# Semaphore accounting reworked: exact per-quad gather totals, and starting credits for list decoding and the dense fallback

A Trainium2 kernel in raw Bass, reviewed for correctness before it was run.

## The reference

~~~python
import numpy as np
import jax
import jax.numpy as jnp
def _softmax(x, axis=-1):
    return jax.nn.softmax(x, axis=axis)
def _gelu(x):
    return jax.nn.gelu(x, approximate=True)
def _silu(x):
    return jax.nn.silu(x)
def _sigmoid(x):
    return jax.nn.sigmoid(x)
def _layernorm(x, axis=-1, eps=1e-05):
    m = jnp.mean(x, axis=axis, keepdims=True)
    v = jnp.var(x, axis=axis, keepdims=True)
    return (x - m) / jnp.sqrt(v + eps)
def _scatter_add(tgt, idx, src, axis=0):
    return tgt.at[idx].add(src)
def _segment_sum(src, seg, n):
    return jax.ops.segment_sum(src, seg, n)
kernel_name = 'mk_adj_preln_d4_adj_r2_b240e2'
def setup_inputs(seed: int=0):
    np.random.seed(seed)
    _w = jnp.asarray
    def _rec_inputs():
        import jax
        import jax.numpy as jnp
        _gk = jax.random.key(seed)
        x = 0.0002279 + 0.9999 * jax.random.normal(jax.random.fold_in(_gk, 1), (8192, 128), jnp.float32)
        _a = jax.random.bernoulli(jax.random.fold_in(_gk, 2), 0.000488281, (8192, 8192))
        adj = _a.astype(jnp.int32)
        return (x, adj)
    x, adj = _rec_inputs()
    def _L0_gnn_setup():
        import jax, jax.numpy as jnp
        import numpy as np
        N = 4096
        IN_F = 128
        OUT_F = 128
        ALPHA = 0.2
        NEG_FILL = -9000000000000000.0
        key = jax.random.key(seed)
        k_adj, k_h, k_w, k_a = jax.random.split(key, 4)
        adj = jax.random.randint(k_adj, (N, N), 0, 2, dtype=jnp.int32)
        h = jax.random.normal(k_h, (N, IN_F), dtype=jnp.float32)
        W = jax.random.normal(k_w, (IN_F, OUT_F), dtype=jnp.float32) * (2.0 / (IN_F + OUT_F)) ** 0.5
        a = jax.random.normal(k_a, (2 * OUT_F, 1), dtype=jnp.float32) * (2.0 / (2 * OUT_F + 1)) ** 0.5
        return {'adj': adj, 'h': h, 'W': W, 'a': a}
    _L0_gnn_all = _L0_gnn_setup()
    _L0_gnn_in = {k: v for k, v in _L0_gnn_all.items() if k in ('W', 'a')}
    del _L0_gnn_all
    def _L1_gnn_setup():
        import jax, jax.numpy as jnp
        import numpy as np
        N = 4096
        IN = 128
        OUT = 128
        THR = 0.0001
        ALPHA = 0.2
        NEG = -1000000000.0
        key = jax.random.key(seed)
        k1, k2, k3, k4 = jax.random.split(key, 4)
        inp = jax.random.normal(k1, (N, IN), jnp.float32)
        W = jax.random.normal(k2, (IN, OUT), jnp.float32) * (1.414 * np.sqrt(2.0 / (IN + OUT)))
        a = jax.random.normal(k3, (2 * OUT, 1), jnp.float32) * (1.414 * np.sqrt(2.0 / (2 * OUT + 1)))
        adj = jax.random.randint(k4, (N, N), 0, 2, jnp.int32)
        return {'input': inp, 'W': W, 'a': a, 'adj': adj, 'M': N}
    _L1_gnn_all = _L1_gnn_setup()
    _L1_gnn_in = {k: v for k, v in _L1_gnn_all.items() if k in ('W', 'a')}
    del _L1_gnn_all
    def _L2_gnn_setup():
        import jax, jax.numpy as jnp
        import numpy as np
        NEG_INF = -9000000000000000.0
        ALPHA = 0.2
        key = jax.random.key(seed)
        k1, k2, k3, k4 = jax.random.split(key, 4)
        N, F_IN, H, D = (4096, 128, 4, 32)
        h = jax.random.normal(k1, (N, F_IN), dtype=jnp.float32)
        adj = jax.random.randint(k2, (N, N), 0, 2, dtype=jnp.int32)
        W = jax.random.normal(k3, (F_IN, H * D), dtype=jnp.float32) * (1.0 / np.sqrt(F_IN))
        a = jax.random.normal(k4, (1, H, 2 * D), dtype=jnp.float32)
        return {'h': h, 'adj': adj, 'W': W, 'a': a}
    _L2_gnn_all = _L2_gnn_setup()
    _L2_gnn_in = {k: v for k, v in _L2_gnn_all.items() if k in ('W', 'a')}
    del _L2_gnn_all
    def _L3_gnn_setup():
        import jax, jax.numpy as jnp
        import numpy as np
        N = 4096
        D_IN = 128
        D_OUT = 128
        ALPHA = 0.2
        NEG = -9000000000000000.0
        key = jax.random.key(seed)
        k1, k2, k3, k4 = jax.random.split(key, 4)
        input = jax.random.normal(k1, (N, D_IN), dtype=jnp.float32)
        adj = jax.random.randint(k2, (N, N), 0, 2, dtype=jnp.int32)
        lim_w = 1.414 * np.sqrt(6.0 / (D_IN + D_OUT))
        W = jax.random.uniform(k3, (D_IN, D_OUT), jnp.float32, -lim_w, lim_w)
        lim_a = 1.414 * np.sqrt(6.0 / (2 * D_OUT + 1))
        a = jax.random.uniform(k4, (2 * D_OUT, 1), jnp.float32, -lim_a, lim_a)
        return {'input': input, 'adj': adj, 'W': W, 'a': a}
    _L3_gnn_all = _L3_gnn_setup()
    _L3_gnn_in = {k: v for k, v in _L3_gnn_all.items() if k in ('W', 'a')}
    del _L3_gnn_all
    return {'x': x, 'adj': adj, 'L0_gnn_W': _L0_gnn_in['W'], 'L0_gnn_a': _L0_gnn_in['a'], 'L1_gnn_W': _L1_gnn_in['W'], 'L1_gnn_a': _L1_gnn_in['a'], 'L2_gnn_W': _L2_gnn_in['W'], 'L2_gnn_a': _L2_gnn_in['a'], 'L3_gnn_W': _L3_gnn_in['W'], 'L3_gnn_a': _L3_gnn_in['a']}
def reference(x, adj, L0_gnn_W, L0_gnn_a, L1_gnn_W, L1_gnn_a, L2_gnn_W, L2_gnn_a, L3_gnn_W, L3_gnn_a):
    import jax
    import jax.numpy as jnp
    def _L0_gnn_ref(adj, h, W, a):
        import jax, jax.numpy as jnp
        import numpy as np
        N = 4096
        IN_F = 128
        OUT_F = 128
        ALPHA = 0.2
        NEG_FILL = -9000000000000000.0
        Wh = h @ W
        Wh1 = Wh @ a[:OUT_F, :]
        Wh2 = Wh @ a[OUT_F:, :]
        e = jax.nn.leaky_relu(Wh1 + Wh2.T, ALPHA)
        attention = jnp.where(adj > 0, e, jnp.float32(NEG_FILL))
        attention = jax.nn.softmax(attention, axis=1)
        h_prime = attention @ Wh
        return jax.nn.elu(h_prime)
    def _L1_gnn_ref(input, W, a, adj, M):
        import jax, jax.numpy as jnp
        import numpy as np
        N = 4096
        IN = 128
        OUT = 128
        THR = 0.0001
        ALPHA = 0.2
        NEG = -1000000000.0
        h = input @ W
        a_src = a[:OUT, 0]
        a_dst = a[OUT:, 0]
        e = jax.nn.leaky_relu((h[:M] @ a_src)[:, None] + (h @ a_dst)[None, :], negative_slope=ALPHA)
        valid = (adj[:M] > 0) & (h.sum(axis=1) != 0)[None, :]
        att = jax.nn.softmax(jnp.where(valid, e, NEG), axis=1)
        att = jnp.where(valid, att, 0.0)
        L = valid.sum(axis=1).astype(h.dtype)
        top = att.max(axis=1)
        attention = jnp.where(att >= THR, att, 0.0) * L[:, None]
        attention = jnp.where((top > THR)[:, None], attention, 0.0)
        h_prime = attention @ h
        return jax.nn.elu(h[:M] + h_prime)
    def _L2_gnn_ref(h, adj, W, a):
        import jax, jax.numpy as jnp
        import numpy as np
        NEG_INF = -9000000000000000.0
        ALPHA = 0.2
        N = h.shape[0]
        H = a.shape[1]
        D = a.shape[2] // 2
        Wh = (h @ W).reshape(N, H, D)
        a_src = a[0, :, :D]
        a_dst = a[0, :, D:]
        s_src = jnp.einsum('nhd,hd->nh', Wh, a_src)
        s_dst = jnp.einsum('nhd,hd->nh', Wh, a_dst)
        e = s_src[:, None, :] + s_dst[None, :, :]
        e = jnp.where(e >= 0, e, ALPHA * e)
        e = jnp.where(adj[:, :, None] > 0, e, NEG_INF)
        attention = jax.nn.softmax(e, axis=1)
        h_prime = jnp.einsum('ijh,jhd->ihd', attention, Wh)
        return jax.nn.elu(h_prime.reshape(N, H * D))
    def _L3_gnn_ref(input, adj, W, a):
        import jax, jax.numpy as jnp
        import numpy as np
        N = 4096
        D_IN = 128
        D_OUT = 128
        ALPHA = 0.2
        NEG = -9000000000000000.0
        h = input @ W
        a1 = a[:D_OUT, 0]
        a2 = a[D_OUT:, 0]
        e = (h @ a1)[:, None] + (h @ a2)[None, :]
        e = jnp.where(e > 0, e, ALPHA * e)
        e = jnp.where(adj > 0, e, NEG)
        attention = jax.nn.softmax(e, axis=1)
        h_prime = attention @ h
        return jax.nn.elu(h_prime)
    h = jnp.maximum(_layernorm(x, axis=-1), 0.0)
    x = x + _L0_gnn_ref(adj, h, L0_gnn_W, L0_gnn_a)
    h = jnp.maximum(_layernorm(x, axis=-1), 0.0)
    x = x + _L1_gnn_ref(h, L1_gnn_W, L1_gnn_a, adj, 8192)
    h = jnp.maximum(_layernorm(x, axis=-1), 0.0)
    x = x + _L2_gnn_ref(h, adj, L2_gnn_W, L2_gnn_a)
    h = jnp.maximum(_layernorm(x, axis=-1), 0.0)
    x = x + _L3_gnn_ref(h, adj, L3_gnn_W, L3_gnn_a)
    return x
_drawn_inputs = setup_inputs
def setup_inputs(seed=0):
    import zlib
    import numpy as np
    out = dict(_drawn_inputs(seed))
    spreads = {}
    factors = {}
    for name, (base, spread) in spreads.items():
        noise = np.random.default_rng([zlib.crc32(name.encode()), seed]).standard_normal(out[name].shape)
        drawn = base * np.exp(spread * noise) if base else spread * noise
        out[name] = jnp.asarray(drawn.astype(out[name].dtype))
    for name, factor in factors.items():
        out[name] = (out[name] * factor).astype(out[name].dtype)
    return out
~~~

## The kernel before

This version passed the check below.

Parts that the change does not touch are left out, as marked.

~~~python
from contextlib import ExitStack
import concourse.bass as bass
from concourse import mybir
ALU = mybir.AluOpType
ACT = mybir.ActivationFunctionType
AX = mybir.AxisListType
F32 = mybir.dt.float32
BF16 = mybir.dt.bfloat16
U8 = mybir.dt.uint8
U16 = mybir.dt.uint16
U32 = mybir.dt.uint32
I32 = mybir.dt.int32
P = 128
EPS = 1e-5
ALPHA = 0.2
THR = 1e-4
BIG = 2.0 ** 100
FLOOR = -2.0 ** 90
ROUND = 12582912.0
SLOTS = 16
HEADS = [1, 1, 4, 1]
FIRST_QUAD = [16, 9, 8, 8]
QUAD_SLOTS = [7, 6, 6, 5, 5, 5, 4, 4, 4, 3, 3, 3, 2, 2, 1]
QMAX = max(QUAD_SLOTS)
PAIR_RUNS = [(1, 2, 7), (5, 2, 5), (9, 2, 4), (13, 1, 2)]
R_S, R_NL, R_ID, RW = 128, 132, 148, 152
T_T, T_AUX, T_S, TW = 128, 129, 132, 136
def slots_of(quad, j):
    return FIRST_QUAD[j] if quad == 0 else QUAD_SLOTS[quad - 1]
def gat_kernel(nc, x, adj, W0, a0, W1, a1, W2, a2, W3, a3, out):
    N, F = x.shape
    T = N // P
    QUADS = T // 4
    HALF = N // 2
    HP = HALF // 2
    SEG = 512
    SEGS = HP // SEG
    CAND = 2 * SEGS * 8
    NC = SLOTS + 1
    NT = N + 1
    ODD0 = N + 1
    Ws, As = [W0, W1, W2, W3], [a0, a1, a2, a3]
    INST = [(l, h) for l in range(4) for h in range(HEADS[l])]
    rec_d = nc.dram_tensor("records_sorted", (N, RW), F32, kind="Internal").ap()
    tab_d = nc.dram_tensor("tables", (2 * NT, TW), F32, kind="Internal").ap()
    with ExitStack() as ctx:
        def sb(name, shape, dt):
            return ctx.enter_context(nc.sbuf_tensor(name, shape, dt))
        def sem(name):
            return ctx.enter_context(nc.semaphore(name))
        REC = sb("REC", [P, T, RW], F32)
        TBL = sb("TBL", [P, T, TW], F32)
        WA = sb("WA", [P, 4, TW], F32)
        WT = sb("WT", [P, P], F32)
        AV = sb("AV", [P, 4, 8], F32)
        IDN = sb("IDN", [P, P], F32)
        ONE = sb("ONE", [P, P], F32)
        ONEN = sb("ONEN", [P, P], F32)
        ZERO = sb("ZERO", [P, P], F32)
        MEAN = sb("MEAN", [P, F], F32)
        MEANR = sb("MEANR", [1, TW], F32)
        C100 = sb("C100", [P, 1], F32)
        ST = sb("ST", [P, 4, 6], F32)
        MV = sb("MV", [P, 4, 2], F32)
        NM = sb("NM", [P, 4], F32)
        VAR = sb("VAR", [P, T], F32)
        RSTD = sb("RSTD", [P, T], F32)
        NEWT = sb("NEWT", [P, T], F32)
        SEED = sb("SEED", [P, T], I32)
        HN = sb("HN", [P, 4, F], F32)
        HT = sb("HT", [P, 2, F], F32)
        NLU = sb("NLU", [P, T, SLOTS], U32)
        IDU = sb("IDU", [P, T], U32)
        DEGH = sb("DEGH", [P, 2 * T], F32)
        DEG = sb("DEG", [P, T], F32)
        RANKF = sb("RANKF", [P, T], F32)
        RANKU = sb("RANKU", [P, T], U32)
        FLAG = sb("FLAG", [P, 4], F32)
        FLAGI = sb("FLAGI", [P, 1], I32)
        AREA = sb("AREA", [P, 4, HALF], I32)
        AREB = sb("AREB", [P, 8192], F32)
        AREC = sb("AREC", [P, 3712], F32)
# ... lines 83 to 101 left out
        CND = part_c(0, [2, CAND])
        CND2 = part_c(128, [CAND])
        TOP = part_c(192, [4, SLOTS])
        CQ = part_c(256, [4, SLOTS])
        D_R = part_c(320, [4, SLOTS])
        D_T = part_c(384, [4, SLOTS])
        D_ODD = part_c(448, [4, SLOTS])
        D_B = part_c(512, [4, SLOTS])
        D_W = part_c(576, [4, SLOTS])
        D_Q = part_c(640, [4, SLOTS])
# ... lines 112 to 114 left out
        UPPERF = part_c(1024, [P])
        CLS = part(0, [NC, T])
        OH = part(1152, [NC, T])
        OHB = part(2304, [NC, T], BF16)
        TOT = part(2944, [NC, T])
        SC = [part(4096, [NC, T]), part(5248, [NC, T])]
        CT = [part(6400, [NC + 1]), part(6432, [NC + 1])]
        UPPER = part(6464, [P], BF16)
        ONEB = part(6528, [P], BF16)
        CNT = part(6592, [T])
        MIS = part(6656, [T])
        VALID = part(6720, [T, SLOTS])
        DCAP = part(7744, [T])
        G0 = part(0, [4, SLOTS, TW])
        GQ = [part(8704 + b * 4 * QMAX * TW, [4, QMAX, TW]) for b in range(2)]
        PR = AREB[:]
        VB = part_c(0, [T, SLOTS])
        SCO = part_c(1024, [4 * SLOTS * 4])
        PRB = part_c(1280, [4 * SLOTS * 4])
        AUX1 = part_c(1536, [4 * SLOTS])
        AUX2 = part_c(1600, [4 * SLOTS])
        MX = part_c(1664, [16])
        Z = part_c(1680, [16])
        RZ = part_c(1696, [16])
        LCNT = part_c(1712, [4])
        TOPA = part_c(1716, [4])
        HH = part_c(1728, [4, F])
        POS = part_c(2240, [4, F])
        NEG = part_c(2752, [4, F])
        EX = sb("EX", [P, 4, F], F32)
        X_ADJ = part(0, [N], I32)
        X_BIAS = part(0, [N])
        X_E = part(N, [N])
        X_T = AREB[:, 0:N]
        X_TC = part_c(0, [T])
        X_TG = part_c(64, [T])
        X_DIAG = part_c(128, [2, P])
        X_ST = part_c(384, [2, 4 * P])
        X_PT = part_c(1408, [2, 4 * P])
        X_M = part_c(2432, [8])
        X_H = part_c(2440, [F])
        X_E1 = part_c(2568, [F])
        def ps(name):
            return ctx.enter_context(nc.psum_tensor(name, [P, 512], F32))
# ... lines 159 to 168 left out
        wt_copied = sem("wt_copied")
        wa_made = sem("wa_made")
        wa_copied = sem("wa_copied")
        adj_loaded = [sem(f"adj_loaded{b}") for b in range(4)]
        mask_made = sem("mask_made")
        mask_read = sem("mask_read")
        codes_ready = sem("codes_ready")
        codes_taken = sem("codes_taken")
        decoded = sem("decoded")
        lists_read = sem("lists_read")
        moments_made = sem("moments_made")
        hn_made = sem("hn_made")
        ht_psum = sem("ht_psum")
        ht_made = sem("ht_made")
        wh_made = sem("wh_made")
        raw_kept = sem("raw_kept")
        rstd_made = sem("rstd_made")
        tb_made = sem("tb_made")
        mean_made = sem("mean_made")
# ... lines 188 to 197 left out
        lists_ready = sem("lists_ready")
        gathered = [sem("gathered_first"), sem("gathered_odd"), sem("gathered_even")]
        g_free = sem("g_free")
        sc_made = sem("sc_made")
# ... lines 202 to 209 left out
        x_diag = sem("dense_diag_made")
        x_tb = sem("dense_t_spread")
        x_tbc = sem("dense_t_copied")
        x_sc = sem("dense_scores_made")
        x_exp = sem("dense_exp_made")
        x_pr = sem("dense_weights_ready")
        x_stg = sem("dense_block_staged")
        x_tr = sem("dense_transposed")
        x_trc = sem("dense_transposed_copied")
        x_acc = sem("dense_summed")
        x_en = sem("dense_en_made")
        x_ex = sem("dense_ex_made")
        x_out = sem("dense_out_made")
        x_stored = sem("dense_out_stored")
        block = ctx.enter_context(nc.Block())
        FIRST_TOTAL = 16 * sum(FIRST_QUAD)
        QUAD_TOTAL = 16 * 4 * QMAX
        TABLE_DMAS = 16 * (QUADS + 1)
        @block.sync
        def _(sp):
            sp.dma_start(REC[:, :, 0:F], x.rearrange("(t p) f -> p t f", p=P)).then_inc(x_loaded, 16)
            def load_adj(t, h):
                sp.dma_start(AREA[:, h % 4, :], adj[bass.ds(t * P, P), (h % 2) * HALF:(h % 2 + 1) * HALF]
                             ).then_inc(adj_loaded[h % 4], 16)
            for h in range(4):
                load_adj(h // 2, h)
# ... lines 236 to 241 left out
            D = F // 4
# ... lines 243 to 263 left out
            with sp.If(overflow == 0):
                sp.wait_ge(rec_scattered, 16 * T)
                rec_v = rec_d.rearrange("(t p) w -> p t w", p=P)
                sp.dma_start(REC[:, 0:4, :], rec_v[:, 0:4, :]).then_inc(rec_loaded, 16)
                sp.wait_ge(rec_loaded, 16)
                sp.dma_start(REC[:, 4:T, :], rec_v[:, 4:T, :]).then_inc(rec_loaded, 16)
                for l in range(1, 4):
                    with sp.Fori(0, QUADS) as q:
# ... lines 272 to 276 left out
            with sp.Else():
                for inst in range(len(INST)):
                    with sp.Fori(0, T) as t:
                        sp.wait_ge(x_adj_free, inst * T + t + 1)
                        sp.dma_start(X_ADJ, adj[bass.ds(t * P, P), :]).then_inc(x_adj, 16)
                sp.wait_ge(x_out, 1)
                sp.dma_start(out.rearrange("(t p) f -> p t f", p=P), REC[:, :, 0:F]).then_inc(x_stored, 16)
                sp.wait_ge(x_stored, 16)
        @block.gpsimd
        def _(pool):
# ... lines 287 to 298 left out
            def decode(i):
                pool.wait_ge(codes_ready, i + 1)
                pool.nop(nofuse=True)
                g.tensor_scalar(D_R, CQ, 0.5, ROUND, ALU.mult, ALU.add)
                g.tensor_scalar(D_B, CQ, 32768.0, None, ALU.is_ge)
# ... lines 304 to 314 left out
                g.tensor_scalar(D_W, D_W, -1.0, 1.0, ALU.mult, ALU.add)
                pool.drain()
                g.tensor_tensor(D_Q, CQ, D_W, ALU.mult).then_inc(codes_taken, 1)
                pool.drain()
                g.tensor_scalar(D_Q, D_Q, 1.0, ROUND, ALU.mult, ALU.add)
                pool.drain()
                g.tensor_scalar(D_R, D_Q, -ROUND, float(-(ODD0 - 1)), ALU.add, ALU.add)
                g.tensor_scalar(D_T, D_Q, -ROUND, float(-(ODD0 - 2)), ALU.add, ALU.add)
                pool.drain()
                pool.wait_ge(lists_read, i)
                pool.nop(nofuse=True)
                g.tensor_tensor(L32[:, :, 0:SLOTS], D_R, D_ODD, ALU.mult)
                g.tensor_tensor(L32[:, :, SLOTS:], D_T, D_B, ALU.mult).then_inc(decoded, 1)
            with pool.Fori(0, QUADS) as i:
                decode(i)
            def gather_layer(l, last):
                pool.wait_ge(table_stored, TABLE_DMAS * l + 64)
                pool.nop(nofuse=True)
                for q in range(QUADS):
                    if q >= 3:
                        pool.wait_ge(g_free, QUADS * l + (q - 2) + 1)
                        pool.nop(nofuse=True)
                    landed = gathered[0 if q == 0 else 2 - q % 2]
                    for j in range(4):
                        for s in range(slots_of(q, j)):
                            t = 4 * q + j
                            last_slot = q > 0 and s == slots_of(q, j) - 1
                            dst = G0[:, j, s, :] if q == 0 else GQ[(q + 1) % 2][:, j, s, :]
                            pool.indirect_dma_start(
                                dst, None, tab_d, bass.IndirectOffsetOnAxis(ap=NLU[:, t, s:s + 1], axis=0),
                                bounds_check=bound, oob_is_err=False,
                            ).then_inc(landed, 16 * (QMAX - s) if last_slot else 16)
                    if last and q >= 2:
                        scatter_quad(q - 2)
                if last:
                    scatter_quad(QUADS - 2)
                    scatter_quad(QUADS - 1)
            def scatter_quad(q):
                pool.wait_ge(x_final, q + 1)
                for j in range(4):
                    t = 4 * q + j
                    pool.indirect_dma_start(out, bass.IndirectOffsetOnAxis(ap=IDU[:, t:t + 1], axis=0),
                                            REC[:, t, 0:F], None, bounds_check=row_bound, oob_is_err=False,
                                            ).then_inc(out_stored, 16)
            pool.wait_ge(flag_ready, 1)
            overflow = pool.value_load(FLAGI[0:1, 0:1])
            with pool.If(overflow == 0):
                for t in range(T):
                    pool.indirect_dma_start(rec_d, bass.IndirectOffsetOnAxis(ap=RANKU[:, t:t + 1], axis=0),
                                            REC[:, t, :], None, bounds_check=row_bound, oob_is_err=False,
                                            ).then_inc(rec_scattered, 16)
                pool.wait_ge(lists_ready, 1)
                with pool.Fori(0, 3) as l:
                    gather_layer(l, False)
                gather_layer(3, True)
        @block.tensor
        def _(pe):
            pe.wait_ge(w_loaded, 16 * 18)
            pe.wait_ge(iotas, 3)
            for l in range(4):
                nc.tensor.transpose(psT[0][:, 0:P], WA[:, l, 0:F], IDN[:]).then_inc(wt_made, 1)
                pe.wait_ge(wt_copied, l + 1)
                nc.tensor.matmul(psW[0][:, 0:8], WT[:], AV[:, l, :], start=True, stop=True).then_inc(wa_made, 1)
                pe.wait_ge(wa_copied, l + 1)
            def project(l, no, j, kept):
                pe.wait_ge(hn_made, no + 1)
                nc.tensor.transpose(psT[j % 2][:, 0:P], HN[:, j, :], IDN[:]).then_inc(ht_psum, 1)
                pe.wait_ge(ht_made, no + 1)
                if kept is not None:
                    pe.wait_ge(*kept)
                nc.tensor.matmul(psW[j][:, 0:TW], HT[:, j % 2, :], WA[:, l, :], start=True, stop=True
                                 ).then_inc(wh_made, 1)
# ... lines 387 to 389 left out
            def average_quad(l, q):
                for j in range(4):
                    pe.wait_ge(tb_made, T * l + 4 * q + j + 1)
                    nc.tensor.matmul(psM[l % 2][:, 0:F], ONEN[:], TBL[:, 4 * q + j, 0:F],
                                     start=type(q) is int and q == 0 and j == 0,
                                     stop=type(q) is int and q == QUADS - 1 and j == 3,
                                     skip_group_check=True).then_inc(mean_made, 1)
            pe.wait_ge(consts, 1)
            for j in range(4):
                project(0, j, j, None)
            with pe.Fori(1, QUADS) as q:
                for j in range(4):
                    project(0, 4 * q + j, j, (raw_kept, 4 * q + j - 3))
            pe.wait_ge(raw_kept, T)
            pe.wait_ge(onehot_made, 1)
            flat = OHB.rearrange("p c t -> p (c t)")
            n = NC * T
# ... lines 407 to 410 left out
            for i, c in enumerate(range(0, n, 512)):
                w = min(512, n - c)
                nc.tensor.matmul((psT[0], psT[1], psW[0])[i][:, 0:w], UPPER, flat[:, c:c + w], start=True, stop=True
                                 ).then_inc(prefix_made, 1)
            average_quad(0, 0)
            with pe.Fori(1, QUADS - 1) as q:
                average_quad(0, q)
            average_quad(0, QUADS - 1)
            pe.wait_ge(miss_made, 1)
            nc.tensor.matmul(psM[1][:, 0:1], ONE[:], FLAG[:, 0:1], start=True, stop=True).then_inc(flag_summed, 1)
            pe.wait_ge(flag_ready, 1)
            overflow = pe.value_load(FLAGI[0:1, 0:1])
            with pe.If(overflow == 0):
                for l in range(1, 4):
                    project_quad(l, 0)
                    average_quad(l, 0)
                    with pe.Fori(1, QUADS - 1) as q:
                        project_quad(l, q)
                        average_quad(l, q)
                    project_quad(l, QUADS - 1)
                    average_quad(l, QUADS - 1)
            with pe.Else():
                for inst, (l, h) in enumerate(INST):
                    D = F // HEADS[l]
                    with pe.Fori(0, T // 2) as i:
                        for b in range(2):
                            n = inst * T + 2 * i + b
                            pe.wait_ge(x_diag, n + 1)
                            nc.tensor.matmul(psX[b][:, 0:P], ONE[:], X_DIAG[:, b, :], start=True, stop=True
                                             ).then_inc(x_tb, 1)
                            pe.wait_ge(x_tbc, n + 1)
                    with pe.Fori(0, T) as t:
                        no = inst * T + t
                        pe.wait_ge(x_pr, no + 1)
                        nc.tensor.matmul(psM[1][:, 0:D], ZERO[:], ZERO[:, 0:D], start=True, stop=False,
                                         skip_group_check=True)
                        with pe.Fori(0, T // 8) as g:
                            for b in range(2):
                                pe.wait_ge(x_stg, no * (T // 4) + 2 * g + b + 1)
                                for c in range(4):
                                    tr = nc.tensor.transpose(psX[b][:, c * P:(c + 1) * P],
                                                             X_ST[:, b, c * P:(c + 1) * P], IDN[:])
                                tr.then_inc(x_tr, 1)
                                pe.wait_ge(x_trc, no * (T // 4) + 2 * g + b + 1)
                                for c in range(4):
                                    nc.tensor.matmul(psM[1][:, 0:D], X_PT[:, b, c * P:(c + 1) * P],
                                                     TBL[:, 8 * g + 4 * b + c, h * D:(h + 1) * D],
                                                     start=False, stop=False, skip_group_check=True)
                        nc.tensor.matmul(psM[1][:, 0:D], ZERO[:], ZERO[:, 0:D], start=False, stop=True,
                                         skip_group_check=True).then_inc(x_acc, 1)
                    if h == HEADS[l] - 1 and l < 3:
                        project_quad(l + 1, 0)
# ... lines 463 to 469 left out
        def _(act):
# ... lines 471 to 476 left out
            def centre(rows, moments, j):
                act.wait_ge(moments_made, moments)
                a.activation(HN[:, j, :], rows, ACT.Identity, bias=NM[:, j:j + 1]).then_inc(hn_made, 1)
            def rectify(no, j):
                act.wait_ge(ht_psum, no + 1)
                a.activation(HT[:, j % 2, :], psT[j % 2][:, 0:P], ACT.Relu).then_inc(ht_made, 1)
            def keep_raw(t, j):
# ... lines 484 to 539 left out
            with act.If(overflow == 0):
                for l in range(4):
                    def quad(q):
                        exp_negative(l, q)
                        if l < 3:
                            centre_quad(l, q)
                            rectify_quad(l, q)
                        if not (type(q) is int and q == QUADS - 1):
                            exp_scores(l, q + 1, QMAX)
                        if l < 3:
                            keep_quad(l, q)
                    exp_scores(l, 0, SLOTS)
                    quad(0)
                    with act.Fori(1, QUADS - 1) as q:
                        quad(q)
                    quad(QUADS - 1)
            with act.Else():
                for inst, (l, h) in enumerate(INST):
                    D = F // HEADS[l]
                    with act.Fori(0, T // 2) as i:
                        for b in range(2):
                            act.wait_ge(x_tb, inst * T + 2 * i + b + 1)
                            nc.scalar.activation(X_T[:, bass.ds(i * (2 * P) + b * P, P)], psX[b][:, 0:P], ACT.Copy
                                                 ).then_inc(x_tbc, 1)
                    with act.Fori(0, T) as t:
                        no = inst * T + t
                        act.wait_ge(x_sc, no + 1)
                        nc.scalar.activation(X_E, X_E, ACT.Exp, bias=X_M[:, 1:2], accum_out=X_M[:, 2:3]
                                             ).then_inc(x_exp, 1)
                        with act.Fori(0, T // 8) as g:
                            for b in range(2):
                                act.wait_ge(x_tr, no * (T // 4) + 2 * g + b + 1)
                                nc.scalar.activation(X_PT[:, b, :], psX[b][:], ACT.Copy).then_inc(x_trc, 1)
                        act.wait_ge(x_en, no + 1)
                        nc.scalar.activation(X_E1[:, 0:D], X_H[:, 0:D], ACT.Exp).then_inc(x_ex, 1)
                    if h == HEADS[l] - 1 and l < 3:
                        with act.Fori(0, QUADS) as q:
                            centre_quad(l, q)
                            rectify_quad(l, q)
                            keep_quad(l, q)
        def moments(dve, v, q):
            for j in range(4):
                v.bn_stats(ST[:, j, :], REC[:, 4 * q + j, 0:F])
            dve.drain()
            for j in range(4):
# ... lines 585 to 587 left out
            v.tensor_scalar(VAR[:, bass.ds(4 * q, 4)], MV[:, :, 1], EPS, None, ALU.add)
        def seed_bits(v, t, n, step):
            at = bass.ds(t, n)
            if step == 0:
                v.tensor_scalar(SEED[:, 0:n], VAR[:, at].bitcast(I32), 1, None, ALU.arith_shift_right)
            else:
                v.tensor_scalar(RSTD[:, at].bitcast(I32), SEED[:, 0:n], -1.0, float(0x5F3759DF),
                                ALU.mult, ALU.add)
        def newton(v, t, n, step):
            at = bass.ds(t, n)
            y, u = RSTD[:, at], NEWT[:, 0:n]
# ... lines 599 to 613 left out
        def fast(dve, v):
            v.memset(area[:, 0:8704 + 8 * QMAX * TW].bitcast(F32), 0.0)
            def read_lists(t, n):
                at = bass.ds(t, n)
                NL = REC[:, at, R_NL:R_NL + SLOTS]
# ... lines 619 to 628 left out
            def PRV(n):
                return PR[:, 0:n * SLOTS].rearrange("p (t s) -> p t s", s=SLOTS)
            dve.wait_ge(rec_loaded, 16)
            read_lists(0, 4)
# ... lines 633 to 635 left out
            for l in range(4):
                if l > 0:
                    mean_row(dve, v, l)
                scores(dve, v, l, 0, None, SLOTS)
                attend(dve, v, l, 0, SLOTS, SLOTS, G0)
                update(dve, v, l, 0)
                scores(dve, v, l, 1, 0, QMAX)
                for first, pairs, k in PAIR_RUNS:
                    for q in over(dve, first, pairs):
                        for b in range(2):
                            attend(dve, v, l, q + b, k, QMAX, GQ[b])
                            update(dve, v, l, q + b)
                            scores(dve, v, l, q + b + 1, q + b, QMAX, 1 - b)
                attend(dve, v, l, QUADS - 1, slots_of(QUADS - 1, 0), QMAX, GQ[0])
                update(dve, v, l, QUADS - 1)
                if l < 3:
                    deviations(dve, v, T - 4, 4)
        def over(eng, first, pairs):
            if pairs == 1:
                yield first
            else:
                with eng.Fori(first, first + 2 * pairs, 2) as q:
                    yield q
        def mean_row(dve, v, l):
            dve.wait_ge(mean_made, T * (l + 1))
            v.tensor_copy(MEANR[:, 0:F], psM[l % 2][0:1, 0:F])
            v.memset(MEANR[:, T_AUX:T_AUX + 1], 0.0).then_inc(meanrow_made, 1)
        def scores(dve, v, l, q, prev, k, b=0):
            H = HEADS[l]
            n = 4 * k * H
            g = G0 if k == SLOTS else GQ[b]
            tiles = bass.ds(4 * q, 4)
            sco = SCO[:, 0:n].rearrange("p (j s h) -> p j s h", j=4, h=H)
            per_slot = lambda ap: ap.unsqueeze(2).to_broadcast([P, 4, k, H])
            heads = lambda ap: ap[:, 0:4 * H].rearrange("p (j h) -> p j h", j=4)
            aux1 = AUX1[:, 0:4 * k].rearrange("p (j s) -> p j s", j=4)
            at = None if prev is None or l == 3 else 4 * prev
            src = REC[:, tiles, R_S:R_S + H] if l == 0 else TBL[:, tiles, T_S:T_S + H]
            if l == 0 and k == SLOTS:
                pass
            elif k == SLOTS:
                dve.wait_ge(tb_made, T * (l + 1))
            if k == SLOTS:
                dve.wait_ge(gathered[0], FIRST_TOTAL * (l + 1))
            else:
                per_layer = QUADS // 2 - b
                count = (q + 1 - b) // 2 if type(q) is int else None
                if count is None:
                    dve.wait_ge(gathered[1 + b], (q + 1 - b) * (QUAD_TOTAL // 2) + l * per_layer * QUAD_TOTAL)
                else:
                    dve.wait_ge(gathered[1 + b], (count + l * per_layer) * QUAD_TOTAL)
            v.tensor_tensor(sco, g[:, :, 0:k, T_T:T_T + H], per_slot(src), ALU.add)
            if l == 1:
                v.tensor_scalar(aux1, g[:, :, 0:k, T_AUX], 0.0, 1.0, ALU.not_equal, ALU.subtract)
            if at is not None:
                seed_bits(v, at, 4, 0)
            dve.drain()
            v.scalar_tensor_tensor(SCO[:, 0:n], SCO[:, 0:n], ALPHA, SCO[:, 0:n], ALU.mult, ALU.max)
            if l == 1:
                v.scalar_tensor_tensor(aux1, aux1, BIG, VB[:, tiles, 0:k], ALU.mult, ALU.add)
            if at is not None:
                seed_bits(v, at, 4, 1)
            dve.drain()
            if l == 1:
                v.tensor_tensor(SCO[:, 0:n], SCO[:, 0:n], AUX1[:, 0:n], ALU.add)
                v.tensor_scalar(AUX2[:, 0:n], AUX1[:, 0:n], 0.0, None, ALU.is_equal)
            else:
                v.tensor_tensor(sco, sco, VB[:, tiles, 0:k].unsqueeze(3).to_broadcast([P, 4, k, H]), ALU.add)
            if at is not None:
                newton(v, at, 4, 0)
            dve.drain()
# ... lines 707 to 722 left out
        def attend(dve, v, l, q, k, kk, g):
            H = HEADS[l]
# ... lines 725 to 768 left out
        def update(dve, v, l, q):
# ... lines 770 to 774 left out
            if l == 3:
                v.scalar_tensor_tensor(rows, EX[:], -1.0, POS, ALU.add, ALU.add).then_inc(x_final, 1)
            else:
                v.scalar_tensor_tensor(rows, EX[:], -1.0, POS, ALU.add, ALU.add)
                dve.drain()
                moments(dve, v, q)
                dve.drain()
        def dense(dve, v):
            for inst, (l, h) in enumerate(INST):
                D = F // HEADS[l]
                if h == 0:
                    dve.wait_ge(mean_made, T * (l + 1))
                    v.tensor_copy(MEAN[:], psM[l % 2][:, 0:F])
                v.tensor_copy(X_TC, TBL[:, :, T_T + h])
                if l == 1:
                    v.tensor_scalar(X_TG, TBL[:, :, T_AUX], 0.0, 1.0, ALU.not_equal, ALU.subtract)
                    dve.drain()
                    v.scalar_tensor_tensor(X_TC, X_TG, BIG, X_TC, ALU.mult, ALU.add)
                dve.drain()
                with dve.Fori(0, T // 2) as i:
                    for b in range(2):
                        dve.wait_ge(x_tb, inst * T + 2 * i + b)
                        v.tensor_scalar(X_DIAG[:, b, :], IDN[:], X_TC[:, bass.ds(2 * i + b, 1)], None, ALU.mult
                                        ).then_inc(x_diag, 1)
                dve.wait_ge(x_tbc, (inst + 1) * T)
                with dve.Fori(0, T) as t:
                    no = inst * T + t
                    v.memset(X_M[:, 3:4], 0.0).then_inc(x_adj_free, 1)
                    dve.wait_ge(x_adj, 16 * no + 16)
                    v.tensor_scalar(X_BIAS, X_ADJ, 0.0, 1.0, ALU.is_gt, ALU.subtract)
                    v.tensor_scalar(X_E, X_T, TBL[:, t, T_S + h:T_S + h + 1], None, ALU.add)
# ... lines 806 to 816 left out
                    v.tensor_scalar(X_M[:, 1:2], X_M[:, 0:1], FLOOR, -1.0, ALU.max, ALU.mult).then_inc(x_sc, 1)
                    dve.wait_ge(x_exp, no + 1)
                    v.tensor_scalar(X_M[:, 4:5], X_M[:, 2:3], 1e-30, None, ALU.max)
                    v.tensor_scalar(X_M[:, 6:7], X_M[:, 2:3], 0.0, None, ALU.is_equal)
# ... lines 821 to 823 left out
                    if l == 1:
# ... lines 825 to 829 left out
                        v.scalar_tensor_tensor(X_M[:, 5:6], X_M[:, 7:8], THR, X_M[:, 3:4], ALU.is_gt, ALU.mult)
                        dve.drain()
                        v.tensor_copy(X_H[:, 0:D], TBL[:, t, 0:D]).then_inc(x_pr, 1)
                    else:
                        v.tensor_scalar(X_H[:, 0:D], MEAN[:, h * D:(h + 1) * D], X_M[:, 6:7], None, ALU.mult
                                        ).then_inc(x_pr, 1)
                    dve.drain()
                    with dve.Fori(0, T // 8) as g:
                        for b in range(2):
                            dve.wait_ge(x_tr, no * (T // 4) + 2 * g + b)
                            v.tensor_copy(X_ST[:, b, :], X_E[:, bass.ds(g * (8 * P) + b * (4 * P), 4 * P)]
                                          ).then_inc(x_stg, 1)
                    dve.wait_ge(x_acc, no + 1)
                    v.scalar_tensor_tensor(X_H[:, 0:D], psM[1][:, 0:D], X_M[:, 5:6], X_H[:, 0:D], ALU.mult, ALU.add)
                    dve.drain()
                    x_rows = REC[:, t, h * D:(h + 1) * D]
                    v.scalar_tensor_tensor(x_rows, X_H[:, 0:D], 0.0, x_rows, ALU.max, ALU.add)
                    v.tensor_scalar(X_H[:, 0:D], X_H[:, 0:D], 0.0, None, ALU.min).then_inc(x_en, 1)
                    dve.drain()
                    dve.wait_ge(x_ex, no + 1)
                    v.scalar_tensor_tensor(x_rows, X_E1[:, 0:D], -1.0, x_rows, ALU.add, ALU.add)
                    dve.drain()
                if h == HEADS[l] - 1 and l < 3:
                    with dve.Fori(0, QUADS) as q:
                        moments(dve, v, q)
# ... lines 855 to 857 left out
        def _(dve):
            v = nc.vector
            v.memset(AV[:], 0.0)
            dve.drain()
            v.memset(AV[:, 1, 1:2], 1.0).then_inc(av_set, 1)
            v.memset(ONEN[:], 1.0 / N)
            v.memset(ZERO[:], 0.0)
            v.memset(MEANR[:], 0.0)
            v.memset(C100[:], -100.0).then_inc(consts, 1)
            dve.wait_ge(x_loaded, 16)
            dve.wait_ge(iotas, 5)
            v.tensor_copy(REC[:, :, R_ID], RANKU[:])
            v.memset(REC[:, :, R_ID + 1:RW], 0.0)
            def codes_of(i, j, half):
                dve.wait_ge(mask_made, 8 * i + 2 * j + half + 1)
                v.tensor_tensor(code[:, half, :], mask[:, half, :].bitcast(U16),
                                pair_code[:, half * HP:(half + 1) * HP], ALU.mult).then_inc(mask_read, 1)
            def candidates(j, half):
                for s in range(SEGS):
                    at = (half * SEGS + s) * 8
                    v.max(CND[:, j % 2, at:at + 8], code[:, half, s * SEG:(s + 1) * SEG])
            def hand_codes(j, first):
                op = v.tensor_copy(CQ[:, j, :], TOP[:, j, :])
                if j == 3:
                    op.then_inc(codes_ready, 1)
            def lists_largest(n):
                dve.wait_ge(decoded, n)
                dve.nop(nofuse=True)
                for j in range(4):
                    v.max(S16[:, j, 0:8], L32[:, j, :])
            def lists_replace():
                for j in range(4):
                    op = v.match_replace(S32[:, j, :], S16[:, j, 0:8], L32[:, j, :], 0.0)
                op.then_inc(lists_read, 1)
            def lists_next():
                for j in range(4):
                    v.max(S16[:, j, 8:16], S32[:, j, :])
            def extract_quad(i):
                first = type(i) is int
                for j in range(4):
                    t = 4 * i + j
                    p1, p2 = (j - 1) % 4, (j - 2) % 4
                    codes_of(i, j, 0)
                    v.bn_stats(ST[:, j, :], REC[:, t, 0:F])
                    dve.drain()
                    candidates(j, 0)
                    if not (first and j < 1):
                        v.max(TOP[:, p1, 0:8], CND[:, p1 % 2, :])
                    if not (first and j < 2):
                        v.max(TOP[:, p2, 8:16], CND2)
                    v.bn_aggr(MV[:, j, :], ST[:, j, :])
                    if not first and j == 3:
                        lists_replace()
                    codes_of(i, j, 1)
                    dve.drain()
                    candidates(j, 1)
                    if not (first and j < 1):
                        v.match_replace(CND2, TOP[:, p1, 0:8], CND[:, p1 % 2, :], 0.0)
                    v.tensor_scalar(NM[:, j:j + 1], MV[:, j, 0:1], -1.0, None, ALU.mult).then_inc(moments_made, 1)
# ... lines 917 to 1018 left out
            v.tensor_scalar(TBL[:, :, T_AUX], RANKF[:], float(NT), None, ALU.add)
            v.tensor_copy(REC[:, :, R_S:R_S + 4], TBL[:, :, T_S:T_S + 4]).then_inc(rank_ready, 1)
            dve.wait_ge(flag_summed, 1)
            v.tensor_copy(FLAGI[:], psM[1][:, 0:1]).then_inc(flag_ready, 1)
# ... lines 1023 to 1030 left out
_INS = ["x", "adj", "L0_gnn_W", "L0_gnn_a", "L1_gnn_W", "L1_gnn_a", "L2_gnn_W", "L2_gnn_a",
        "L3_gnn_W", "L3_gnn_a"]
_OUTS = [((8192, 128), "float32")]
def kernel(**inputs):
# ... lines 1035 to 1040 left out
    for name in _INS:
        a = _np.ascontiguousarray(inputs[name])
        arrays[f"in_{name}_dram"] = a
        args.append(nc.dram_tensor(f"in_{name}_dram", a.shape, _mybir.dt.from_np(a.dtype), kind="ExternalInput").ap())
    for i, (shape, dtype) in enumerate(_OUTS):
        dt = _mybir.dt.from_np(_np.dtype(dtype))
        args.append(nc.dram_tensor(f"out_{i}_dram", shape, dt, kind="ExternalOutput").ap())
# ... lines 1048 to 1051 left out
~~~

## The change

The gathers of each quad now raise their semaphore by a plain 16 per DMA, instead of padding the last slot up to a fixed total. `landed_by` computes the exact running total for quads of one parity, and the vector engine waits on it, with a linear form inside the two-trip register loops. Three producer/consumer semaphores (`lists_free`, `x_tb`, `x_tr`) also gain one starting credit, so that every wait on them is for at least 1 and is met by a real increment.

~~~diff
--- before.py
+++ after.py
@@ -174,9 +174,9 @@
         mask_read = sem("mask_read")
         codes_ready = sem("codes_ready")
         codes_taken = sem("codes_taken")
         decoded = sem("decoded")
-        lists_read = sem("lists_read")
+        lists_free = sem("lists_free")
         moments_made = sem("moments_made")
         hn_made = sem("hn_made")
         ht_psum = sem("ht_psum")
         ht_made = sem("ht_made")
@@ -221,10 +221,12 @@
         x_ex = sem("dense_ex_made")
         x_out = sem("dense_out_made")
         x_stored = sem("dense_out_stored")
         block = ctx.enter_context(nc.Block())
-        FIRST_TOTAL = 16 * sum(FIRST_QUAD)
-        QUAD_TOTAL = 16 * 4 * QMAX
+        def landed_by(quad):
+            if quad == 0:
+                return 16 * sum(FIRST_QUAD)
+            return sum(16 * 4 * slots_of(k, 0) for k in range(2 - quad % 2, quad + 1, 2))
         TABLE_DMAS = 16 * (QUADS + 1)
         @block.sync
         def _(sp):
             sp.dma_start(REC[:, :, 0:F], x.rearrange("(t p) f -> p t f", p=P)).then_inc(x_loaded, 16)
@@ -320,9 +322,9 @@
                 pool.drain()
                 g.tensor_scalar(D_R, D_Q, -ROUND, float(-(ODD0 - 1)), ALU.add, ALU.add)
                 g.tensor_scalar(D_T, D_Q, -ROUND, float(-(ODD0 - 2)), ALU.add, ALU.add)
                 pool.drain()
-                pool.wait_ge(lists_read, i)
+                pool.wait_ge(lists_free, i + 1)
                 pool.nop(nofuse=True)
                 g.tensor_tensor(L32[:, :, 0:SLOTS], D_R, D_ODD, ALU.mult)
                 g.tensor_tensor(L32[:, :, SLOTS:], D_T, D_B, ALU.mult).then_inc(decoded, 1)
             with pool.Fori(0, QUADS) as i:
@@ -337,14 +339,13 @@
                     landed = gathered[0 if q == 0 else 2 - q % 2]
                     for j in range(4):
                         for s in range(slots_of(q, j)):
                             t = 4 * q + j
-                            last_slot = q > 0 and s == slots_of(q, j) - 1
                             dst = G0[:, j, s, :] if q == 0 else GQ[(q + 1) % 2][:, j, s, :]
                             pool.indirect_dma_start(
                                 dst, None, tab_d, bass.IndirectOffsetOnAxis(ap=NLU[:, t, s:s + 1], axis=0),
                                 bounds_check=bound, oob_is_err=False,
-                            ).then_inc(landed, 16 * (QMAX - s) if last_slot else 16)
+                            ).then_inc(landed, 16)
                     if last and q >= 2:
                         scatter_quad(q - 2)
                 if last:
                     scatter_quad(QUADS - 2)
@@ -429,8 +430,10 @@
                         average_quad(l, q)
                     project_quad(l, QUADS - 1)
                     average_quad(l, QUADS - 1)
             with pe.Else():
+                pe.nop(nofuse=True).then_inc(x_tb, 1)
+                pe.nop(nofuse=True).then_inc(x_tr, 1)
                 for inst, (l, h) in enumerate(INST):
                     D = F // HEADS[l]
                     with pe.Fori(0, T // 2) as i:
                         for b in range(2):
@@ -557,9 +560,9 @@
                 for inst, (l, h) in enumerate(INST):
                     D = F // HEADS[l]
                     with act.Fori(0, T // 2) as i:
                         for b in range(2):
-                            act.wait_ge(x_tb, inst * T + 2 * i + b + 1)
+                            act.wait_ge(x_tb, inst * T + 2 * i + b + 2)
                             nc.scalar.activation(X_T[:, bass.ds(i * (2 * P) + b * P, P)], psX[b][:, 0:P], ACT.Copy
                                                  ).then_inc(x_tbc, 1)
                     with act.Fori(0, T) as t:
                         no = inst * T + t
@@ -567,9 +570,9 @@
                         nc.scalar.activation(X_E, X_E, ACT.Exp, bias=X_M[:, 1:2], accum_out=X_M[:, 2:3]
                                              ).then_inc(x_exp, 1)
                         with act.Fori(0, T // 8) as g:
                             for b in range(2):
-                                act.wait_ge(x_tr, no * (T // 4) + 2 * g + b + 1)
+                                act.wait_ge(x_tr, no * (T // 4) + 2 * g + b + 2)
                                 nc.scalar.activation(X_PT[:, b, :], psX[b][:], ACT.Copy).then_inc(x_trc, 1)
                         act.wait_ge(x_en, no + 1)
                         nc.scalar.activation(X_E1[:, 0:D], X_H[:, 0:D], ACT.Exp).then_inc(x_ex, 1)
                     if h == HEADS[l] - 1 and l < 3:
@@ -644,9 +647,10 @@
                     for q in over(dve, first, pairs):
                         for b in range(2):
                             attend(dve, v, l, q + b, k, QMAX, GQ[b])
                             update(dve, v, l, q + b)
-                            scores(dve, v, l, q + b + 1, q + b, QMAX, 1 - b)
+                            scores(dve, v, l, q + b + 1, q + b, QMAX, 1 - b,
+                                   (first + b + 1, first + b + 3) if pairs > 1 else None)
                 attend(dve, v, l, QUADS - 1, slots_of(QUADS - 1, 0), QMAX, GQ[0])
                 update(dve, v, l, QUADS - 1)
                 if l < 3:
                     deviations(dve, v, T - 4, 4)
@@ -659,9 +663,9 @@
         def mean_row(dve, v, l):
             dve.wait_ge(mean_made, T * (l + 1))
             v.tensor_copy(MEANR[:, 0:F], psM[l % 2][0:1, 0:F])
             v.memset(MEANR[:, T_AUX:T_AUX + 1], 0.0).then_inc(meanrow_made, 1)
-        def scores(dve, v, l, q, prev, k, b=0):
+        def scores(dve, v, l, q, prev, k, b=0, run=None):
             H = HEADS[l]
             n = 4 * k * H
             g = G0 if k == SLOTS else GQ[b]
             tiles = bass.ds(4 * q, 4)
@@ -670,21 +674,20 @@
             heads = lambda ap: ap[:, 0:4 * H].rearrange("p (j h) -> p j h", j=4)
             aux1 = AUX1[:, 0:4 * k].rearrange("p (j s) -> p j s", j=4)
             at = None if prev is None or l == 3 else 4 * prev
             src = REC[:, tiles, R_S:R_S + H] if l == 0 else TBL[:, tiles, T_S:T_S + H]
-            if l == 0 and k == SLOTS:
-                pass
-            elif k == SLOTS:
+            if l > 0 and k == SLOTS:
                 dve.wait_ge(tb_made, T * (l + 1))
             if k == SLOTS:
-                dve.wait_ge(gathered[0], FIRST_TOTAL * (l + 1))
+                dve.wait_ge(gathered[0], landed_by(0) * (l + 1))
             else:
-                per_layer = QUADS // 2 - b
-                count = (q + 1 - b) // 2 if type(q) is int else None
-                if count is None:
-                    dve.wait_ge(gathered[1 + b], (q + 1 - b) * (QUAD_TOTAL // 2) + l * per_layer * QUAD_TOTAL)
+                of_layer = landed_by(QUADS - 1 - b)
+                if type(q) is int:
+                    dve.wait_ge(gathered[1 + b], l * of_layer + landed_by(q))
                 else:
-                    dve.wait_ge(gathered[1 + b], (count + l * per_layer) * QUAD_TOTAL)
+                    start, end = run
+                    step = (landed_by(end) - landed_by(start)) // (end - start)
+                    dve.wait_ge(gathered[1 + b], q * step + (l * of_layer + landed_by(start) - step * start))
             v.tensor_tensor(sco, g[:, :, 0:k, T_T:T_T + H], per_slot(src), ALU.add)
             if l == 1:
                 v.tensor_scalar(aux1, g[:, :, 0:k, T_AUX], 0.0, 1.0, ALU.not_equal, ALU.subtract)
             if at is not None:
@@ -792,9 +795,9 @@
                     v.scalar_tensor_tensor(X_TC, X_TG, BIG, X_TC, ALU.mult, ALU.add)
                 dve.drain()
                 with dve.Fori(0, T // 2) as i:
                     for b in range(2):
-                        dve.wait_ge(x_tb, inst * T + 2 * i + b)
+                        dve.wait_ge(x_tb, inst * T + 2 * i + b + 1)
                         v.tensor_scalar(X_DIAG[:, b, :], IDN[:], X_TC[:, bass.ds(2 * i + b, 1)], None, ALU.mult
                                         ).then_inc(x_diag, 1)
                 dve.wait_ge(x_tbc, (inst + 1) * T)
                 with dve.Fori(0, T) as t:
@@ -835,9 +838,9 @@
                                         ).then_inc(x_pr, 1)
                     dve.drain()
                     with dve.Fori(0, T // 8) as g:
                         for b in range(2):
-                            dve.wait_ge(x_tr, no * (T // 4) + 2 * g + b)
+                            dve.wait_ge(x_tr, no * (T // 4) + 2 * g + b + 1)
                             v.tensor_copy(X_ST[:, b, :], X_E[:, bass.ds(g * (8 * P) + b * (4 * P), 4 * P)]
                                           ).then_inc(x_stg, 1)
                     dve.wait_ge(x_acc, no + 1)
                     v.scalar_tensor_tensor(X_H[:, 0:D], psM[1][:, 0:D], X_M[:, 5:6], X_H[:, 0:D], ALU.mult, ALU.add)
@@ -866,9 +869,9 @@
             v.memset(C100[:], -100.0).then_inc(consts, 1)
             dve.wait_ge(x_loaded, 16)
             dve.wait_ge(iotas, 5)
             v.tensor_copy(REC[:, :, R_ID], RANKU[:])
-            v.memset(REC[:, :, R_ID + 1:RW], 0.0)
+            v.memset(REC[:, :, R_ID + 1:RW], 0.0).then_inc(lists_free, 1)
             def codes_of(i, j, half):
                 dve.wait_ge(mask_made, 8 * i + 2 * j + half + 1)
                 v.tensor_tensor(code[:, half, :], mask[:, half, :].bitcast(U16),
                                 pair_code[:, half * HP:(half + 1) * HP], ALU.mult).then_inc(mask_read, 1)
@@ -887,9 +890,9 @@
                     v.max(S16[:, j, 0:8], L32[:, j, :])
             def lists_replace():
                 for j in range(4):
                     op = v.match_replace(S32[:, j, :], S16[:, j, 0:8], L32[:, j, :], 0.0)
-                op.then_inc(lists_read, 1)
+                op.then_inc(lists_free, 1)
             def lists_next():
                 for j in range(4):
                     v.max(S16[:, j, 8:16], S32[:, j, :])
             def extract_quad(i):
~~~

## The check

The check is the build for the chip, then a run in the instruction-level simulator with its race detector on. The run must end, and the outputs must be finite and agree with the reference within bounds. The ways it can end:

A. it passes
B. a data race: two accesses to the same memory (SBUF, PSUM or DRAM) that nothing orders, a PSUM bank conflict among them
C. a semaphore race: a wait that different increments can meet, or an increment or clear that is not ordered with a wait and can change what the wait sees
D. deadlock or hang: instructions wait on each other for ever, whether the build finds the cycle, the simulator stops, or the run times out
E. NaN or inf turns up in an output or on the way
F. wrong values: finite, but they differ from the reference by more than the check allows
G. a read of memory that was never written or still holds another tile's data, or an access out of bounds
H. the build refuses the kernel: no space, an operand or instruction that the hardware rules do not allow, or a check of the builder such as low-precision accumulation
I. the chip stops the program with an error

## The review, before the run

**Gather totals (fast path).** This deserves the least trust, because increments and waits are computed in different places.

- Pool raises `gathered[0 if q == 0 else 2 - q % 2]` by 16 per DMA, with `slots_of(q, j)` DMAs for each of four tiles.
- Odd quads 1, 3, …, 15 have 7, 6, 5, 4, 4, 3, 2, 1 slots. That is 32 × 64 = 2048 per layer.
- Even quads 2, …, 14 have 6, 5, 5, 4, 3, 3, 2 slots. That is 28 × 64 = 1792 per layer.
- `landed_by(QUADS - 1 - b)` gives `landed_by(15)` = 2048 for b=0 and `landed_by(14)` = 1792 for b=1. These match `gathered[1]` and `gathered[2]`.
- Quad 0 has 41 DMAs, so 656 per layer, and the wait is `landed_by(0) * (l + 1)`.

**Register form.** Every run in `PAIR_RUNS` with `pairs > 1` has exactly two trips, so a line through two points is exact. The argument `(first + b + 1, first + b + 3)` names the quads that `q + b + 1` takes.

| Quads | Totals | Step |
|---|---|---|
| 2, 4 | 384, 704 | 160 |
| 3, 5 | 832, 1152 | 160 |
| 6, 8 | 1024, 1280 | 128 |
| 7, 9 | 1408, 1664 | 128 |
| 10, 12 | 1472, 1664 | 96 |
| 11, 13 | 1856, 1984 | 64 |

- Each difference is even, so `//` loses nothing.
- The constant `landed_by(start) - step * start` is positive in each case; the smallest is 384 − 320 = 64.
- The run at 13 has one pair. There `over` yields an int, `run` is None and the int branch is taken: 14 waits for 1792 and 15 for 2048, each plus `l * of_layer`.
- The parity argument `1 - b` sends quad `q + 1` (even) to `gathered[2]` and quad `q + 2` (odd) to `gathered[1]`.

**Can a later quad's increments meet an earlier wait?** Quad q ≥ 3 is issued after `pool.wait_ge(g_free, QUADS * l + (q - 2) + 1)`. That means quad q−2, the previous user of that buffer and semaphore, has been attended and its gather wait has passed. At a layer boundary, `table_stored` for the next layer needs the projection of every updated quad, so quads 14 and 15 have been consumed. Exact totals therefore leave no wait that can be met early or by mixed increments.

**Unfilled slots.** `scores` still reads all `QMAX` slots. Slots not gathered hold zeros from the memset in `fast`, or older rows whose landing an earlier wait covered. This is unchanged.

**`lists_free`.** The credit comes from `v.memset(REC[:, :, R_ID + 1:RW], 0.0).then_inc(lists_free, 1)`, ahead of all extraction on the same engine as `lists_replace`.
- Pool waits for `i + 1`, which is the credit plus i replacements, as before.
- Decode 0 already needs `codes_ready` ≥ 1, which DVE raises after that memset, so no cycle appears.
- Decode 15 needs 16 = 1 + 15, and the fifteenth replacement is in `extract_quad(15)`, before the last codes are handed over.

**Dense fallback.** PE adds one credit to `x_tb` and one to `x_tr` by `pe.nop(nofuse=True)`.
- After matmul n, `x_tb` is n + 2. ACT waits for n + 2; DVE waits for n + 1, meaning n matmuls done.
- `x_tr` follows the same arithmetic, with T//4 = 16 steps per tile.
- By the Trainium skill's PSUM page, a nop's increment is no completion signal. Here it stands for no data, and the first matmul cannot start before DVE has seen it through `x_diag`, so the order is fixed.
- The nops sit inside `pe.Else()`, as do the dense waits. With mean degree 4 the slot limits hold comfortably for the seeded graph, so this branch should only be built.

**Other points.**
- `if l > 0 and k == SLOTS` is equivalent to the old two-branch form.
- The largest gather count is 8192, below the old 14336.
- No shape, dtype or arithmetic changes.
- The shown code has no remaining use of `lists_read`, `FIRST_TOTAL` or `QUAD_TOTAL`. A leftover in an omitted line would break the build, but nothing shown suggests one.

Chances: A 91%, B 2%, C 2%, D 2%, E 0.5%, F 1%, G 0.5%, H 1%, I 0%.

Forecast: A

## The result

The version passed the check.

## Why

**Gather totals.** Pool raises `landed` by 16 per DMA, and DVE waits on sums from `landed_by`. Both sides take their slot counts from the same lists, so a changed count moves both; for later quads `landed_by` counts four tiles with the slots of tile 0, which is what `slots_of` gives every tile. Odd quads add 32 slots × 64 = 2048 per layer and even quads 28 × 64 = 1792. These are `landed_by(15)` and `landed_by(14)`, the two values of `of_layer`. Quad 1 is awaited outside the loops, with 7 × 64 = 448 plus `l * of_layer`.

Many DMAs share one semaphore, and a wait for their full total is safe if nothing beyond that total can have been issued. `pool.wait_ge(g_free, QUADS * l + (q - 2) + 1)` gives that within a layer. Quad q joins the count only after quad q−2, the previous user of that buffer and semaphore, is finished. Across layers `table_stored` holds back quads 1 and 2. The lines that raise `g_free` and `table_stored` are left out; the version before relied on the same gates and passed.

**The linear form.** A register loop cannot index a Python list, so the wait is `q * step + (...)`. A straight line fits the totals only because each register loop has two trips. A third trip would generally leave the line. Quads 2, 4, 6 total 384, 704, 1024 and happen to lie on one, but 4, 6, 8 give 704, 1024, 1280 and do not. The pair `(first + b + 1, first + b + 3)` names the quads passed as `q + b + 1`. Writing `first + b` there would give the wrong parity and totals, so a wait could pass early or never. Where `pairs` is 1, `over` yields an int and the exact branch runs.

**`lists_free`.** The credit rides on `v.memset(REC[:, :, R_ID + 1:RW], 0.0)`, on the engine that later runs `lists_replace`, so all its increments come from one queue. `pool.wait_ge(lists_free, i + 1)` therefore still means i replacements. Had only one side moved, the result would have been either a decode overwriting `L32` too early or one waiting for a replacement too many. The credit does not depend on Pool's decode, so it closes no cycle.

**`x_tb` and `x_tr`.** PE gives each one credit at the head of `pe.Else()`, and both kinds of reader add one. ACT waits for n + 2, so matmul n (for `x_tr`, transpose group n) has finished. DVE waits for n + 1, so n matmuls (or groups) have finished. PE's first matmul waits for `x_diag`, which DVE raises only after seeing the credit; `x_stg` does the same for `x_tr`. Had ACT kept its old `+ 1`, it could have copied `psX` one step early.

**What the evidence does not settle.** The result does not say whether the dense branch was executed. The edge probability of 0.000488281 gives a mean degree of 4, and the expected Poisson counts stay within the slot limits. In standard deviations the tightest quad limit is quad 2: about 907 nodes of degree 7 or more are expected, and the limit is 1024. A single node of degree 17 or more would also exceed the 16 slots; about 0.01 such nodes are expected. If the fast path was taken, the dense arithmetic rests on reading alone (not run). No run with only one of the changes applied is shown, so the pass cannot be divided among them.

## On a chip

No chip run is shown. The Trainium skill's DMA page supports waiting for the full total when several DMAs share a semaphore, because intermediate values do not say which bytes have landed; every gather wait here is such a total as long as the `g_free` and `table_stored` gates hold later gathers back. The dense branch's credits and waits stay open on a chip as long as no input that overflows the slot limits has been run.

## The review in hindsight

The review forecast a pass and was right. The deciding step was to compute both sides with real numbers: 2048 and 1792 per layer, the table of two-point lines, and then the question whether a later quad's increments could meet an earlier wait, closed with the `g_free` line and, across layers, `table_stored`.

Two small gaps remain. Quad 1, awaited by `scores(dve, v, l, 1, 0, QMAX)`, is missing from the table; it is 448 plus `l * of_layer` and is sound. The statement that the slot limits "hold comfortably for the seeded graph" came without figures. Counting expected nodes per degree puts the nearest quad limit about four standard deviations away, and a node of more than 16 neighbours has a chance of about 1%. That supports it for the fast path without proving it, and other overflow conditions may sit in lines left out.

## What to carry to other kernels

When padded semaphore increments are replaced by exact ones, recompute each wait from the same table the producer loops over, and check that the next increments on that semaphore are held back until the wait has passed or all the increments it counts have landed. A wait that is linear in a loop register is exact only if the totals are linear over that loop's trips, so count the trips. When a starting credit is added, move every wait on that semaphore, on every engine, by the same amount, and check that the credit is ordered before the first real increment.
